# A change to a kernel

A Trainium2 kernel in raw Bass. Each change is traced through the code before it is run; then its result is given, and at the end why.

## The inputs

From the reference program:

~~~python
kernel_name = 'mk_gnn_ffn_d2_gnn_r8_2f459b'
~~~

The reference program's inputs, by name, type and shape:

~~~text
x: float32 [6250, 256]
src: int32 [200000]
dst: int32 [200000]
L0_gnn_W: float32 [256, 256]
L0_gnn_attn_l: float32 [4, 64]
L0_gnn_attn_r: float32 [4, 64]
L0_gnn_bias: float32 [256]
L0_ffn_gate_w: float32 [256, 8]
L0_ffn_gate_b: float32 [8]
L0_ffn_w1: float32 [8, 256, 1024]
L0_ffn_b1: float32 [8, 1024]
L0_ffn_w2: float32 [8, 1024, 256]
L0_ffn_b2: float32 [8, 256]
L1_gnn_W0: float32 [256, 256]
L1_gnn_b0: float32 [256]
L1_gnn_g0: float32 [256]
L1_gnn_bt0: float32 [256]
L1_gnn_W1: float32 [256, 256]
L1_gnn_b1: float32 [256]
L1_gnn_g1: float32 [256]
L1_gnn_bt1: float32 [256]
L1_ffn_Wr: float32 [256, 8]
L1_ffn_br: float32 [8]
L1_ffn_ln_g: float32 [8, 256]
L1_ffn_ln_b: float32 [8, 256]
L1_ffn_W1: float32 [8, 256, 1024]
L1_ffn_b1: float32 [8, 1024]
L1_ffn_W2: float32 [8, 1024, 256]
L1_ffn_b2: float32 [8, 256]
~~~

## The kernel

This version passes the check below. Parts that the changes do not touch are left out, as marked.

~~~python
import math
from contextlib import ExitStack
import numpy as np
import concourse.bass as bass
from concourse import mybir
F32 = mybir.dt.float32
I32 = mybir.dt.int32
BF16 = mybir.dt.bfloat16
F16 = mybir.dt.float16
F32R = mybir.dt.float32r
ALU = mybir.AluOpType
ACT = mybir.ActivationFunctionType
AX_X = mybir.AxisListType.X
RMAX = bass.bass_isa.ReduceOp.max
P = 128
D = 256
KC = D // P
N = 6250
NT = math.ceil(N / P)
LAST = N - (NT - 1) * P
TB = 7
# ... lines 22 to 24 left out
HEADS = 4
HD = D // HEADS
E = 200000
EB = 256
NB = math.ceil(E / EB)
NBP = NB + 2
UN = 16
GS = 8
# ... lines 33 to 42 stand in the diff
GW = D + HEADS
MW = GW + 1
# ... lines 45 to 59 left out
ARENA = 30720
VB = 2048
NVB = NBP * EB // VB
VT = math.ceil((N + (E - 1) // VB) / P)
# ... lines 64 to 69 left out
WG = math.ceil(NW / P)
UW = 4
UNITS = NW // UW
# ... lines 73 to 76 left out
BCOL = BK * P
OR = 16
PG = 4
LB = 8
KB = 2
AT = NT * P
# ... lines 83 to 88 left out
NC = NT // CT
CW = CT * P
assert NC * CT == NT and NC % 2 == 1
def wait(eng, sem, value):
    if isinstance(value, int) and value <= 0:
        return
    eng.wait_ge(sem, value)
def rolled(eng, count, body):
    body(0)
    with eng.Fori(1, count) as i:
        body(i)
class Chain:
    def __init__(self, eng, sem):
        self.eng, self.sem, self.n = eng, sem, 0
    def __call__(self, ins):
        self.n += 1
        ins.then_inc(self.sem, 1)
        self.eng.wait_ge(self.sem, self.n)
def build(nc, x, src, dst, g0_w, g0_al, g0_ar, g0_bias, f0_gw, f0_gb, f0_w1, f0_b1, f0_w2, f0_b2,
          g1_w0, g1_b0, g1_g0, g1_bt0, g1_w1, g1_b1, g1_g1, g1_bt1, f1_wr, f1_br, f1_lg, f1_lb,
          f1_w1, f1_b1, f1_w2, f1_b2, out):
    src_pad = nc.dram_tensor("src_pad", [NBP * EB], I32).ap()
# ... lines 111 to 116 stand in the diff
    edge_rows = nc.dram_tensor("edge_rows", [NKEPT * EB, AW], F32).ap()
    expert_flat = nc.dram_tensor("expert_in", [P * ZROW], F32).ap()
# ... lines 119 to 121 left out
    with ExitStack() as ctx:
        ctx.enter_context(nc.allow_non_contiguous_dma(reason="a few short index and bias loads"))
        def sb(name, shape, dt=F32):
            return ctx.enter_context(nc.sbuf_tensor(name, shape, dt))
        taken = []
        def sem(name):
            taken.append(nc.alloc_semaphore(name=name))
            return taken[-1]
# ... lines 130 to 133 left out
        psum_all = ctx.enter_context(nc.psum_tensor("banks", [P, 8 * 512], F32))
        psum = [psum_all[:, i * 512:(i + 1) * 512] for i in range(8)]
# ... lines 136 to 138 left out
        arena = sb("arena", [P, ARENA])
        used = [0]
        def room(width):
            used[0] += width
# ... lines 143 to 148 stand in the diff
        got = room(GS * 2 * AW).rearrange("p (u j n) -> p u j n", u=GS, j=2)
        msg = room(RB * 2 * AW).rearrange("p (u j n) -> p u j n", u=RB, j=2)
# ... lines 151 to 163 left out
        w2_sb = arena[:, 0:W2W].rearrange("p (e c d) -> p e c d", e=NE, c=FC)
        w1_ring = arena[:, W2W:W2W + 2 * KC * FF].rearrange("p (s c f) -> p s c f", s=2, c=KC)
# ... lines 166 to 172 stand in the diff
        wgcn_at = ARENA - KC * D
        lists_end = used[0]
# ... lines 175 to 180 left out
        iota_n = sb("iota_n", [P, P])
        rings = sb("rings", [P, TB * (D + AW)])
        y_ring = rings[:, 0:TB * D].rearrange("p (t d) -> p t d", t=TB)
# ... lines 184 to 190 stand in the diff
        y_out = rings[:, y_at:y_at + 2 * D].rearrange("p (s d) -> p s d", s=2)
        y_near = rings[:, y_at + 2 * D:y_at + 3 * D]
# ... lines 193 to 212 left out
        small = sb("small", [P, 64])
# ... lines 214 to 219 left out
        slot = sb("slot", [P, 4, NT], I32)
        number = sb("number", [P, NT])
# ... lines 222 to 228 stand in the diff
        ident16 = sb("ident16", [P, P], BF16)
        tri16 = sb("tri16", [P, P], BF16)
# ... lines 231 to 237 stand in the diff
            return a[:, bass.ds(v, 1)]
        k_c, k_x, k_pad, k_stats = sem("k_c"), sem("k_x"), sem("k_pad"), sem("k_stats")
        with nc.Block() as block:
# ... lines 241 to 267 left out
            def _(sp):
# ... lines 269 to 276 left out
                while done < rowsp:
                    n = min(P, rowsp - done)
                    lo = E + 4 * done
                    for to, c in ((src_pad, 0), (dst_pad, 4)):
                        sp.dma_start(to[lo:lo + 4 * n].rearrange("(a b) -> a b", b=4),
# ... lines 282 to 289 stand in the diff
            def tmp(width):
                at[0] += width
# ... lines 292 to 298 left out
            trow = both[0:1, 0:BCOL]
# ... lines 300 to 303 left out
            wnum, wlow, pstart = tmp(WG), tmp(WG), tmp(WG)
            pcol, wcol, ccol, lowcol, c4 = (tmp(BK) for _ in range(5))
# ... lines 306 to 312 stand in the diff
            tmp(GS * EB + GS * 2 * AW)
            msg_at = at[0]
# ... lines 315 to 319 left out
            ind = tmp(WG * BCOL // 2).bitcast(BF16).rearrange("p (g n) -> p g n", g=WG)
# ... lines 321 to 464 left out
                                                    ).then_inc(g_, 16)
                    pool.wait_ge(g_, 32 * BK)
# ... lines 467 to 472 stand in the diff
                    link(dve.tensor_tensor(by_pair(rel), by_pair(rel),
                                           lowcol.unsqueeze(2).broadcast_to([P, BK, CH]), ALU.subtract))
# ... lines 475 to 484 left out
                    mark["pairs"] = link.n
# ... lines 486 to 491 stand in the diff
                        dve.tensor_scalar((kcols16, bcols16)[a][:, k * P:(k + 1) * P], psum[n % 8][:, 0:P], 16384.0, None,
# ... lines 493 to 502 left out
                clear = sem("clear")
# ... lines 504 to 512 left out
                def fill_dve(dve):
                        dve.wait_ge(t_, 2 * BK)
                        for p in range(BP):
                            if p % LB == 0:
                                if p >= OR:
                                    dve.wait_ge(done, (p - OR + LB) // PG)
                                dve.tensor_tensor(oh_b[:, p // LB % (OR // LB), :, :], lanes16,
                                                  bcols16[:, p:p + LB].unsqueeze(1).broadcast_to([P, P, LB]), ALU.is_equal)
                            if p % KB == 0:
                                last = dve.tensor_tensor(oh_k[:, p // KB % (OR // KB), :, :], keys16,
                                                         kcols16[:, p:p + KB].unsqueeze(1).broadcast_to([P, KEYS, KB]),
                                                         ALU.is_equal)
                                if p % LB == LB - KB:
# ... lines 526 to 532 stand in the diff
                            if p % 16 == 0:
                                at_ = load_many(mybir.EngineType.PE, ptab, p, 16, 0, 7 * 512 + UNITS,
                                                "a bank masked to 7 << 9, in a leading step with a count of 1 to UNITS under it")
                            bank = at_[p % 16]
                            if p % PG == 0:
# ... lines 538 to 540 left out
                                if p % LB == 0:
                                    pe.wait_ge(hot, p // LB + 1)
# ... lines 543 to 550 left out
                def fill_act(act):
# ... lines 552 to 559 left out
                        for u in range(UNITS):
# ... lines 561 to 569 left out
                            if u + UR < UNITS:
                                act.wait_ge(copied, u + 1)
                                act.copy(unit(u), blank.unsqueeze(1).broadcast_to([P, UW, KEYS])).then_inc(zeroed, 1)
                            if j == 0 and t:
                                store(t - 1)
                        store(VT - 1)
# ... lines 576 to 600 stand in the diff
                    body(0)
# ... lines 602 to 611 stand in the diff
                            pool.indirect_dma_start(out=got[:, r, j, :], out_offset=None, in_=table0,
# ... lines 613 to 615 left out
                def fetch_edges(pool):
                        for n in range(NKEPT):
                            turn, r = divmod(n, GS)
                            i, k = divmod(n, len(KEPT))
                            wait(pool, s_st[r], 16 * turn)
# ... lines 621 to 628 left out
                def keep_sp(sp):
                        for n in range(NKEPT):
                            turn, r = divmod(n, GS)
                            sp.wait_ge(s_keep[r], 32 * (turn + 1))
                            sp.dma_start(edge_rows[n * EB:(n + 1) * EB, :].rearrange("(j p) d -> p j d", p=P),
                                         got[:, r, :, :]).then_inc(s_st[r], 16)
                        for r in range(GS):
                            sp.wait_ge(s_st[r], 16 * stores[r])
                def walk_sp(sp):
                        def load(i, u):
                            wait(sp, s_m, UN * i + u - GS + 1)
# ... lines 640 to 685 stand in the diff
                            wait(dve, s_den, UN * i + u - RB + 1)
                            dve.tensor_reduce(zsum, banks_e[u].rearrange("p j k h -> p j h k"), AX_X,
                                              ALU.add).then_inc(s_c, 1)
                        def score_left(i, u):
                            zsum = zt[:, u % RB, :, :]
                            dve.wait_ge(s_c, 2 * (UN * i + u) + 1)
                            if u in KEPT:
                                dve.wait_ge(s_ld[u], 16 * (i + 1))
                            else:
                                dve.wait_ge(s_g[u], 32 * (i + 1))
                            dve.tensor_tensor(zsum, zsum, got[:, u % GS, :, D:AW], ALU.add).then_inc(s_c, 1)
                        def score_max(i, u):
                            dve.wait_ge(s_c, 2 * (UN * i + u) + 2)
                            dve.tensor_tensor(zt[:, u % RB, :, 0:4], zt[:, u % RB, :, 0:4], zt[:, u % RB, :, 4:8],
# ... lines 700 to 788 stand in the diff
                    def _(dve):
# ... lines 790 to 813 left out
        cooked = acc_flat[:, 0:2 * PCH * EB].rearrange("p (a k e) -> p a k e", a=2, k=PCH)
# ... lines 815 to 820 left out
        trow = acc_flat[0:1, base + 8:base + 8 + PCOL]
        ind = acc_flat[:, base + 8 + PCOL:base + 8 + 2 * PCOL]
        trow2 = acc_flat[0:1, base + 8 + PCOL:base + 8 + PCOL + PAIRS + 4]
        b2 = base + 8 + 2 * PCOL
        pcol = acc_flat[:, b2:b2 + PCH]
        tcol = acc_flat[:, b2 + 8:b2 + 8 + PCH]
        bcol = acc_flat[:, b2 + 16:b2 + 16 + PCH]
# ... lines 828 to 834 stand in the diff
        zero_to = expert_flat[0:P * zspan].rearrange("(p c) -> p c", p=P)
        count_sp, count_rows, count_dve, count_pe, fetch_pairs, attend_and_count = count_plan()
        with nc.Block() as block:
            @block.sync
            def _(sp):
                sp.dma_start(last_i.rearrange("a (b c) -> a b c", c=1),
                             dst_pad.rearrange("(a b c) -> a b c", a=1, c=EB)[:, :, EB - 1:EB]).then_inc(q_in, 16)
# ... lines 842 to 844 left out
                sp.dma_start(xres[0:LAST, NT - 1, :], x[(NT - 1) * P:N, :]).then_inc(k_x, 16)
# ... lines 846 to 851 stand in the diff
                sp.wait_ge(k_x, 16 * ((NT - 1) // 8 + 1))
# ... lines 853 to 872 left out
            def _(dve):
# ... lines 874 to 887 left out
                dve.wait_ge(q_pe, 2)
                link(dve.tensor_copy(tcol, psum[2][:, 0:PCH]))
                link(dve.tensor_tensor(bcol, pcol, tcol, ALU.subtract))
                link(dve.tensor_scalar(bidx, bcol, float(NBP - 1), None, ALU.min))
                link(dve.tensor_scalar(lowcol, tcol, float(P), None, ALU.mult))
# ... lines 893 to 914 stand in the diff
                            n = (2 * k + a) * 2 + j
                            dve.wait_ge(q_pe, 3 + n)
                            dve.tensor_copy(to.rearrange("p (c j) -> p j c", j=2)[:, j, k * P:(k + 1) * P],
                                            psum[n % 8][:, 0:P]).then_inc(q_t, 1)
            @block.tensor
            def _(pe):
                pe.wait_ge(q_v, 1)
# ... lines 922 to 924 left out
                last.then_inc(q_pe, 1)
                pe.wait_ge(q_v, 6)
# ... lines 927 to 929 left out
                for h in range(2):
                    last = pe.matmul(psum[3 + h][0:1, 0:PCOL // 2], tile_one[0:NT, 0:1],
# ... lines 932 to 938 stand in the diff
                            n = (2 * k + a) * 2 + j
                            if n >= 8:
                                pe.wait_ge(q_t, n - 7)
                            pe.transpose(psum[n % 8][:, 0:P], cooked[:, a, k, j * P:(j + 1) * P],
                                         ident[:, :]).then_inc(q_pe, 1)
        def row_stats(tag, sync=None, landed=None, made=None):
            s_st, s_v, s_sq = sem(tag + "_st"), sem(tag + "_v"), sem(tag + "_sq")
# ... lines 946 to 975 left out
        def project(tag, width, w_sb, rows_of, evac, load, n_load, before=None, n_before=0, store=None, gather=None):
            s = {n: sem(tag + "_" + n) for n in ("w", "y", "t", "yt", "f", "e", "b", "q", "h", "n")}
# ... lines 978 to 1061 left out
                    def turn(i, u):
                        k = i * TB + u
                        pe.wait_ge(s["y"], k + 1)
                        wait(pe, s["yt"], k - 1)
                        for c in range(KC):
                            last = pe.transpose(psum[TURN[u]][:, c * P:(c + 1) * P],
                                                cols(y_ring[:, u, :], c), ident[:, :])
                        last.then_inc(s["t"], 1)
# ... lines 1070 to 1077 left out
                    def body(i):
                        for u in range(TB):
                            turn(i, u)
                            if u:
                                product(i, u - 1)
                            elif not (isinstance(i, int) and i == 0):
                                product(i - 1, TB - 1)
# ... lines 1085 to 1091 left out
                sem(tag + "_" + n) for n in ("bias", "pe", "v", "r", "c", "acc", "blank", "wiped",
                                             "k", "d", "s", "sq", "first", "mean", "clear"))
            wipe_to = expert_flat.rearrange("(p i j c) -> p i j c", p=P, i=VT // 2, j=4)
            s_a = [sem(f"{tag}_a{c}") for c in range(NC)]
            o_cv, o_used, o_h = (sem(tag + "_" + n) for n in ("cv", "used", "h"))
# ... lines 1097 to 1102 left out
            def steps(eng, body):
                body(0)
                body(1)
                with eng.Fori(2, half) as i:
                    body(i)
# ... lines 1108 to 1154 left out
                    def body(i):
                        for u in range(2):
                            tile(i, u)
# ... lines 1158 to 1161 left out
                    def widen(t, u, c):
                        act.wait_ge(s_a[c], 16 * t + 16)
                        wait(act, o_used, NC * t + c - 1)
                        w = (u + c) % 2
                        act.copy(a_wide[:, w * CW:(w + 1) * CW], a_ring[:, c, :]).then_inc(o_cv, 1)
# ... lines 1167 to 1174 left out
                    def body(i):
                        for u in range(2):
                            t = 2 * i + u
                            early = isinstance(t, int)
                            for c in range(NC):
                                widen(t, u, c)
                                if c == 1 and not (early and t < 1):
                                    upper_sum(t - 1, 1 - u)
                                if c == 5 and not (early and t < 2):
                                    squares_of(t - 2, u)
# ... lines 1185 to 1247 left out
        def own_peaks():
# ... lines 1249 to 1256 left out
            with nc.Block() as block:
# ... lines 1258 to 1273 left out
                def _(dve):
                    def pair(n, own_, t):
                        at = [1]
                        def link(ins):
                            ins.then_inc(f_v, 1)
                            at[0] += 1
                            dve.wait_ge(f_v, ops * n + at[0])
# ... lines 1281 to 1300 left out
                    with dve.If(is_wide(dve)):
# ... lines 1302 to 1304 left out
                        with dve.Fori(0, STEPS) as i:
                            for w in range(UN // 4):
                                word = dve.value_load(tpack[0:1, bass.ds(UN // 4 * i + w, 1)],
                                                      min_val=0, max_val=(1 << 24) - 1)
# ... lines 1309 to 1312 left out
                def _(pe):
                    with pe.If(is_wide(pe)):
                        with pe.Fori(0, PAIRS) as n:
                            pe.wait_ge(f_v, ops * n + 4 + 2 * HEADS)
                            for j in range(2):
# ... lines 1318 to 1324 stand in the diff
                sp.dma_start(attn[:, a, :], v.rearrange("h d -> (h d)").partition_broadcast(P)).then_inc(s, 16)
        def build_gat(dve, s):
# ... lines 1327 to 1482 left out
                sem(tag + "_" + n) for n in ("w", "w2", "keep", "y", "t", "yt", "f", "v", "a", "hit", "pre", "row",
                                             "slot", "bn", "var", "root", "ln"))
# ... lines 1485 to 1523 left out
                    def weights(e):
                        sp.dma_start(w2_sb[:, e, :, :], w2[e].rearrange("(c k) d -> k c d", c=FC)).then_inc(s_w2, 16)
# ... lines 1526 to 1593 left out
                    def turn(t):
                        g, u = divmod(t, TB)
                        pe.wait_ge(s_y, t + 1)
                        wait(pe, s_yt, t - 2)
                        for c in range(KC):
                            last = pe.transpose(cols(psum[t % 3], c), cols(gate_rows(g, u), c), ident[:, :])
                        last.then_inc(s_t, 1)
# ... lines 1601 to 1784 left out
                sem(tag + "_" + n) for n in ("w", "b", "bt", "t", "x", "h", "hm", "y", "yo", "go", "p", "c", "k"))
# ... lines 1786 to 1794 left out
            def steps(eng, body):
                body(0)
                with eng.Fori(1, half - 1) as i:
                    body(i)
                body(half - 1)
# ... lines 1800 to 1812 left out
                    def load(k, u):
                        r = sp.value_load(tile_r[0:1, bass.ds(k, 1)], min_val=0, max_val=NE * RT1)
                        wait(sp, s_p, k - 1)
                        sp.dma_start(x_in[:, u, :], expert_in[bass.ds(r * P, P), :]).then_inc(s_in[u], 16)
# ... lines 1817 to 1825 left out
                    def body(i):
                        for u in range(2):
                            k = 2 * i + u
                            if not (isinstance(k, int) and k + 2 >= tiles):
                                load(k + 2, u)
                                load_w1(k + 2, u)
# ... lines 1832 to 1877 left out
                        def link(ins):
                            ins.then_inc(s_c, 1)
                            at[0] += 1
                            dve.wait_ge(s_c, links * k + at[0])
# ... lines 1882 to 1907 left out
                    def body(i):
                        for u in range(2):
                            k = 2 * i + u
                            if not last_(k):
                                rows_in(k + 1, 1 - u)
                            if not first(k):
                                rows_out(k - 1, 1 - u)
                            if not last_(k):
                                keep(k + 1, 1 - u)
# ... lines 1917 to 1944 left out
                    def turn(k, u):
                        pe.wait_ge(s_in[u], 8 * (k - u) + 16)
                        wait(pe, s_x, k - 1)
                        for c in range(KC):
                            last = pe.transpose(cols(psum[4 + u], c), cols(x_in[:, u, :], c), ident[:, :])
                        last.then_inc(s_t, 1)
# ... lines 1951 to 1973 left out
                    def body(i):
                        for u in range(2):
                            k = 2 * i + u
                            e = None if first(k) else expert(k - 1)
                            layer1(k, u)
                            if not last_(k):
                                turn(k + 1, 1 - u)
                            if not first(k):
                                layer2(k - 1, 1 - u, e)
# ... lines 1983 to 1985 left out
            def load(sp, s):
                sp.dma_start(wgcn, w.rearrange("(c k) n -> k c n", c=KC)).then_inc(s, 16)
# ... lines 1988 to 2006 left out
            s_m, s_v, s_sq = (sem(tag + "_" + n) for n in ("m", "v", "sq"))
# ... lines 2008 to 2074 left out
~~~

## The check

Each version is built for the chip and then run in the instruction-level simulator with its race detector on. The run must end, and the outputs must be finite and agree with the reference within bounds. A version can fail by a data race, a semaphore race, a deadlock, NaN or inf, wrong values, a read of memory that it has not written, or a refusal by the build. The simulator fills memory that was never written with NaN and refuses most reads of bytes that still belong to an earlier tile.

## Change 1, to the kernel above

~~~diff
--- before.py
+++ after.py
@@ -33,10 +33,13 @@
 RB = 4
 PAIRS = math.ceil((NB + NT - 1) / UN) * UN
 STEPS = PAIRS // UN
+HALF = PAIRS // 2
+TR = 8
+NS = 4
 KEPT = (0, 2, 5, 7, 9, 12, 14)
 LIVE = tuple(u for u in range(UN) if u not in KEPT)
 NKEPT = len(KEPT) * STEPS
-assert UN % GS == 0 and GS % RB == 0
+assert UN % GS == 0 and GS % RB == 0 and UN % (2 * NS) == 0
 PCH = math.ceil(PAIRS / P)
 PCOL = PCH * P
 AW = 264
@@ -111,6 +114,7 @@
     dst_pad = nc.dram_tensor("dst_pad", [NBP * EB], I32).ap()
     src_cols = nc.dram_tensor("src_cols", [P, PCOL * 2], I32).ap()
     dst_cols = nc.dram_tensor("dst_cols", [P, PCOL * 2], F32).ap()
+    near_rows = nc.dram_tensor("near_rows", [PAIRS * EB], F16).ap()
     table0 = nc.dram_tensor("table0", [NT * P, AW], F32).ap()
     counts = nc.dram_tensor("counts", [VT * P, AT], F16).ap()
     x_kept = nc.dram_tensor("x_kept", [(NT + 1) * P, D], F32).ap()
@@ -143,6 +147,7 @@
             return arena[:, used[0] - width:used[0]]
         acc_flat = room(NT * AW)
         acc = acc_flat.rearrange("p (t d) -> p t d", t=NT)
+        acc_x = room(AW)
         src_sb = room(PCOL * 2).bitcast(I32)
         dst_sb = room(PCOL * 2)
         onehot = room(GS * EB).rearrange("p (u j n) -> p u j n", u=GS, j=2)
@@ -166,7 +171,7 @@
         b2_bc = arena[:, W2W + 2 * KC * FF:W2W + 2 * KC * FF + NE * D]
         send_at = W2W + 2 * KC * FF + NE * D
         assert send_at + 2 * 2 * TB * RW <= ARENA
-        zeros_at = NT * AW + 4 * PCOL + GS * EB + 2 * GS * AW + 2 * RB * AW + P
+        zeros_at = (NT + 1) * AW + 4 * PCOL + GS * EB + 2 * GS * AW + 2 * RB * AW + P
         parts = nc.alloc_sbuf_tensor_at("parts", [P, NT * 2 * D], F32R, offset=arena_at).ap()
         ring_at = NT * 2 * D
         a_ring = arena[:, ring_at:ring_at + AT // 2].bitcast(F16).rearrange("p (c n) -> p c n", c=NC)
@@ -184,7 +189,8 @@
         yt_ring = sb("yt_ring", [P, 3, D])
         stage_flat = rings[:, TB * D:]
         stage = stage_flat.rearrange("p (t d) -> p t d", t=TB)
-        onehot_t = stage_flat[:, 0:RB * P].bitcast(BF16).rearrange("p (u j n) -> p u j n", u=RB, j=2)
+        onehot_t = stage_flat[:, 0:TR * P].bitcast(BF16).rearrange("p (u e) -> p u e", u=TR)
+        near_bc = dst_sb[:, 0:NS * EB].bitcast(F16).rearrange("p (s u e) -> p s u e", s=NS, u=2)
         hmid = rings[:, 0:2 * FF].rearrange("p (s c n) -> p s c n", s=2, c=FC)
         x_in = rings[:, 2 * FF:2 * FF + 2 * RW].rearrange("p (s d) -> p s d", s=2)
         y_at = 2 * FF + 2 * RW
@@ -222,7 +228,8 @@
         aside = sb("aside", [P, 1])
         idx_ring = sb("idx_ring", [P, 2 * GS], I32)
         tpack = sb("tpack", [1, PAIRS // 4], I32)
-        tpack3 = sb("tpack3", [1, PAIRS // 4], I32)
+        tpack_acc = sb("tpack_acc", [1, PAIRS // 4], I32)
+        fresh = sb("fresh", [1, STEPS], I32)
         tile_e = sb("tile_e", [1, P], I32)
         tile_r = sb("tile_r", [1, P], I32)
         real_of = sb("real_of", [P, 2, VT])
@@ -231,7 +238,7 @@
         all16 = sb("all16", [P, P], BF16)
         wide = sb("wide", [1, 1], I32)
         def pair_of(i, u):
-            return UN * i + u
+            return UN // 2 * i + u // 2 + HALF * (u % 2)
         def cols(a, c):
             return a[:, c * P:(c + 1) * P]
         def own(a, v):
@@ -282,8 +289,8 @@
                                      idx_ring[0:n, c:c + 4]).then_inc(k_pad, 16)
                     done += n
                 sp.wait_ge(k_pad, 16 * (2 + 2 * math.ceil(rowsp / P)))
-        q_in, q_c, q_pe, q_g, q_t, q_o, q_v, q_z, q_zero = (sem(n) for n in
-            ("q_in", "q_c", "q_pe", "q_g", "q_t", "q_o", "q_v", "q_z", "q_zero"))
+        q_in, q_c, q_pe, q_g, q_t, q_o, q_v, q_z, q_zero, q_near, q_rows = (sem(n) for n in
+            ("q_in", "q_c", "q_pe", "q_g", "q_t", "q_o", "q_v", "q_z", "q_zero", "q_near", "q_rows"))
         HB = NBP // 2
         def count_plan():
             at = [0]
@@ -306,7 +313,7 @@
             cidx, c4_i = tmp(BK).bitcast(I32), tmp(BK).bitcast(I32)
             kiota = tmp(KEYS)
             assert at[0] <= NT * AW
-            at[0] = NT * AW + 4 * PCOL
+            at[0] = (NT + 1) * AW + 4 * PCOL
             onehot_at = at[0]
             onehot16 = onehot.rearrange("p u j n -> p (u j n)").bitcast(BF16).rearrange(
                 "p (u j n w) -> p u j n w", u=GS, j=2, w=2)
@@ -467,6 +474,26 @@
             def attend():
                 v_, pe_, t_ = (sem("cook_" + n) for n in ("v", "pe", "t"))
                 mark = {}
+                tag, gw, mw = "gat_walk", AW, MW
+                s_oh, s_t, s_b, s_z, s_w, s_den, s_m, s_a, s_acc, s_c, s_one, s_low, s_up, s_near, s_lanes = (
+                    sem(tag + "_" + n) for n in ("oh", "t", "b", "z", "w", "den", "m", "a", "acc", "c", "one", "low", "up",
+                                                 "near", "lanes"))
+                s_row = [sem(f"{tag}_row{r}") for r in range(NS)]
+                s_g = {u: sem(f"{tag}_g{u}") for u in LIVE}
+                s_ld = {u: sem(f"{tag}_ld{u}") for u in KEPT}
+                s_keep = [sem(f"{tag}_keep{r}") for r in range(GS)]
+                s_st = [sem(f"{tag}_st{r}") for r in range(GS)]
+                stores = [len(range(r, NKEPT, GS)) for r in range(GS)]
+                near16 = rings[:, 0:PCOL].bitcast(F16)
+                pair_lanes = rings[:, PCOL:PCOL + P].bitcast(F16).rearrange("p (n j) -> p n j", j=2)
+                hot16 = rings[:, PCOL + P:PCOL + P + RB * P].bitcast(BF16).rearrange("p (r n j) -> p r n j", r=RB, j=2)
+                assert PCOL + P + RB * P <= TB * D
+                zt = small[:, :].rearrange("p (u j h) -> p u j h", u=RB, j=2)
+                banks_e = [psum[2 + u % 2][:, 0:48].rearrange("p (j k h) -> p j k h", j=2, k=3) for u in range(UN)]
+                banks_a = [psum[4 + 2 * (u % 2)] for u in range(UN)]
+                mark_at = [(4 + u % 2) * 512 + 511 for u in range(UN)]
+                banks_w = [psum[u % 2][:, 0:2 * HEADS].rearrange("p (j h) -> p j h", j=2) for u in range(UN)]
+                assert mw < 512
                 def cook_dve(dve):
                     link = Chain(dve, v_)
                     link(dve.tensor_copy(rel, dst_i))
@@ -486,6 +513,7 @@
                     link(dve.memset(blank, 0.0))
                     link(dve.tensor_copy(keys16, kiota.unsqueeze(2).broadcast_to([P, KEYS, KB])))
                     mark["cooked"] = link.n
+                    dve.tensor_scalar(near16, dst_sb, 16384.0, None, ALU.min).then_inc(s_near, 1)
                     for n in range(2 * BK):
                         k, a = n // 2, n % 2
                         dve.wait_ge(pe_, 1 + n)
@@ -526,7 +554,7 @@
                                     last.then_inc(hot, 1)
                         dve.wait_ge(done, BP // PG)
                         dve.wait_ge(copied, UNITS)
-                        dve.memset(acc_flat[:, AT:], 0.0).then_inc(clear, 1)
+                        dve.memset(arena[:, AT:(NT + 1) * AW], 0.0).then_inc(clear, 1)
                 def fill_pe(pe):
                         pe.wait_ge(v_, mark["cooked"])
                         for p in range(BP):
@@ -576,25 +604,6 @@
                         for u in range(2):
                             act.wait_ge(stored[u], 16 * (VT // 2))
                         act.copy(acc_flat[:, 0:AT], blank[:, 0:1].broadcast_to([P, AT])).then_inc(clear, 1)
-                tag, gw, mw = "gat_walk", AW, MW
-                s_oh, s_t, s_ht, s_b, s_z, s_w, s_den, s_m, s_a, s_acc, s_c, s_one, s_low, s_up, s_near = (
-                    sem(tag + "_" + n) for n in ("oh", "t", "ht", "b", "z", "w", "den", "m", "a", "acc", "c", "one", "low", "up",
-                                                 "near"))
-                s_g = {u: sem(f"{tag}_g{u}") for u in LIVE}
-                s_ld = {u: sem(f"{tag}_ld{u}") for u in KEPT}
-                s_keep = [sem(f"{tag}_keep{r}") for r in range(GS)]
-                s_st = [sem(f"{tag}_st{r}") for r in range(GS)]
-                stores = [len(range(r, NKEPT, GS)) for r in range(GS)]
-                near16 = rings[:, 0:PCOL].bitcast(F16)
-                pair_lanes = rings[:, PCOL:PCOL + P].bitcast(F16).rearrange("p (n j) -> p n j", j=2)
-                hot16 = rings[:, PCOL + P:PCOL + P + RB * P].bitcast(BF16).rearrange("p (r n j) -> p r n j", r=RB, j=2)
-                assert PCOL + P + RB * P <= TB * D
-                zt = small[:, :].rearrange("p (u j h) -> p u j h", u=RB, j=2)
-                banks_t = [psum[u % 2][:, 0:EB] for u in range(UN)]
-                banks_e = [psum[2 + u % 2][:, 0:48].rearrange("p (j k h) -> p j k h", j=2, k=3) for u in range(UN)]
-                banks_a = [psum[4 + u % RB] for u in range(UN)]
-                banks_w = [psum[4 + u % RB][:, 512 - 2 * HEADS:512].rearrange("p (j h) -> p j h", j=2) for u in range(UN)]
-                assert mw + 2 * HEADS <= 512
                 def final(i):
                     return isinstance(i, int) and i == STEPS - 1
                 def steps(eng, body):
@@ -602,10 +611,10 @@
                     with eng.Fori(1, STEPS - 1) as i:
                         body(i)
                     body(STEPS - 1)
-                def tiles_of(eng, i, kind, table):
+                def tiles_of(eng, first, n, kind, table):
                     words = nc.values_load_multi_w_load_instructions(
-                        table[0:1, bass.ds(i * (UN // 4), UN // 4)], engines=(kind,), min_val=0, max_val=(1 << 24) - 1,
-                        skip_runtime_bounds_check_because="four tile numbers, each a count of at most NT - 1, in six bits each")[1]
+                        table[0:1, bass.ds(first, n)], engines=(kind,), min_val=0, max_val=(1 << 24) - 1,
+                        skip_runtime_bounds_check_because="four tile numbers, each a count of at most NT, in six bits each")[1]
                     return lambda u: eng.snap((words[u // 4] // (1 << (6 * (u % 4)))) % 64)
                 def fetch(pool, r, pair, landed):
                         for j in range(2):
@@ -640,46 +649,68 @@
                             row = (len(KEPT) * i + KEPT.index(u)) * EB
                             sp.dma_start(got[:, u % GS, :, :], edge_rows[bass.ds(row, EB), :].rearrange(
                                 "(j p) d -> p j d", p=P)).then_inc(s_ld[u], 16)
-                        rolled(sp, STEPS, lambda i: [load(i, u) for u in KEPT])
+                        def load_row(i, v):
+                            wait(sp, s_t, UN * i + 2 * (v - NS) + 2)
+                            at_ = (UN // 2 * i + v) * 2 * EB
+                            sp.dma_start(near_bc[:, v % NS, :, :].rearrange("p u e -> p (u e)"),
+                                         near_rows[bass.ds(at_, 2 * EB)].partition_broadcast(P)).then_inc(s_row[v % NS], 16)
+                        sp.wait_ge(s_near, 1)
+                        for v in range(2):
+                            load_row(0, v)
+                        def body(i):
+                            for u in range(UN):
+                                if u % 2 == 0 and (u + 4 < UN or not final(i)):
+                                    v = u // 2 + 2
+                                    load_row(i + v // (UN // 2), v % (UN // 2))
+                                if u in KEPT:
+                                    load(i, u)
+                        steps(sp, body)
                 def walk_act(act):
-                        def copy_onehot(i, u):
-                            act.wait_ge(s_t, UN * i + u + 1)
-                            act.copy(onehot_t[:, u % RB, :, :].rearrange("p j n -> p (j n)"), banks_t[u]).then_inc(s_ht, 1)
                         def widen(i, u):
                             n = UN * i + u
                             act.wait_ge(s_oh, n + 1)
                             wait(act, s_a, n - GS + 1)
                             act.copy(onehot[:, u % GS, :, :], hot16[:, u % RB, :, :].rearrange("p n j -> p j n")).then_inc(s_up, 1)
                         def weights(i, u):
+                            n = UN * i + u
                             z = zt[:, u % RB, :, 0:4]
-                            act.wait_ge(s_z, UN * i + u + 1)
+                            act.wait_ge(s_z, n + 1)
                             act.activation(z, z, ACT.Relu, scale=-1.0).then_inc(s_low, 1)
-                            act.wait_ge(s_low, UN * i + u + 1)
-                            wait(act, s_acc, UN * i + u - RB + 1)
+                            act.wait_ge(s_low, n + 1)
                             act.activation(banks_w[u], z, ACT.Exp, scale=-1.0).then_inc(s_w, 1)
+                            wait(act, s_a, n - RB + 1)
                             act.activation(msg[:, u % RB, :, D:GW], z, ACT.Exp, scale=-1.0).then_inc(s_den, 1)
-                        for u in range(3):
+                        def collect(i, u, t):
+                            n = UN * i + u
+                            act.wait_ge(s_a, n + 1)
+                            wait(act, s_acc, n)
+                            act.copy(arena[:, bass.ds(t * AW, mw)], banks_a[u][:, 0:mw]).then_inc(s_acc, 1)
+                        for u in range(RB):
                             widen(0, u)
-                            copy_onehot(0, u)
-                        widen(0, 3)
-                        weights(0, 0)
+                        for u in range(2):
+                            weights(0, u)
+                        act.wait_ge(clear, 2)
                         def body(i):
+                            tile = tiles_of(act, i * (UN // 4), UN // 4, mybir.EngineType.Activation, tpack_acc)
                             for u in range(UN):
-                                if u + 1 < UN or not final(i):
-                                    weights(i + (u + 1) // UN, (u + 1) % UN)
-                                if u + 3 < UN or not final(i):
-                                    copy_onehot(i + (u + 3) // UN, (u + 3) % UN)
+                                if u + 2 < UN or not final(i):
+                                    weights(i + (u + 2) // UN, (u + 2) % UN)
                                 if u + RB < UN or not final(i):
                                     widen(i + (u + RB) // UN, (u + RB) % UN)
+                                collect(i, u, tile(u))
                         steps(act, body)
                 def walk_dve(dve):
                         def make_onehot(i, u):
-                            n = UN * i + u
-                            wait(dve, s_t, n - RB + 1)
-                            wait(dve, s_up, n - RB + 1)
+                            wait(dve, s_up, UN * i + u - RB + 1)
                             dve.tensor_tensor(hot16[:, u % RB, :, :], pair_lanes,
                                               near16[:, bass.ds(2 * pair_of(i, u), 2)].unsqueeze(1).broadcast_to([P, P, 2]),
                                               ALU.is_equal).then_inc(s_oh, 1)
+                        def make_turned(i, u):
+                            v = u // 2
+                            dve.wait_ge(s_row[v % NS], 16 * (UN // 2 // NS * i + v // NS + 1))
+                            wait(dve, s_b, UN * i + u - TR + 1)
+                            dve.tensor_scalar(onehot_t[:, u % TR, :], near_bc[:, v % NS, u % 2, :], number[:, 0:1], None,
+                                              ALU.is_equal).then_inc(s_t, 1)
                         def score_sum(i, u):
                             zsum = zt[:, u % RB, :, :]
                             dve.wait_ge(s_b, UN * i + u + 1)
@@ -700,89 +731,78 @@
                                               ALU.max).then_inc(s_z, 1)
                         def messages(i, u):
                             dve.wait_ge(s_w, UN * i + u + 1)
+                            wait(dve, s_a, UN * i + u - RB + 1)
                             dve.tensor_tensor(
                                 msg[:, u % RB, :, 0:D].rearrange("p j (h d) -> p j h d", h=HEADS),
                                 got[:, u % GS, :, 0:D].rearrange("p j (h d) -> p j h d", h=HEADS),
                                 banks_w[u].unsqueeze(3).broadcast_to([P, 2, HEADS, HD]),
                                 ALU.mult).then_inc(s_m, 1)
-                        def collect(i, u, t):
-                            n = UN * i + u
-                            dve.wait_ge(s_a, n + 1)
-                            wait(dve, s_acc, n)
-                            cell = arena[:, bass.ds(t * AW, mw)]
-                            dve.tensor_tensor(cell, cell, banks_a[u][:, 0:mw], ALU.add).then_inc(s_acc, 1)
                         dve.memset(msg[:, :, :, GW:AW], 1.0).then_inc(s_one, 1)
-                        dve.tensor_scalar(near16, dst_sb, 16384.0, None, ALU.min).then_inc(s_near, 1)
-                        dve.tensor_copy(pair_lanes, iota_n[:, :].unsqueeze(2).broadcast_to([P, P, 2])).then_inc(s_near, 1)
-                        dve.wait_ge(s_near, 2)
-                        for u in range(RB + 1):
-                            make_onehot(0, u)
-                        for u in range(2):
+                        dve.tensor_copy(pair_lanes, iota_n[:, :].unsqueeze(2).broadcast_to([P, P, 2])).then_inc(s_lanes, 1)
+                        dve.wait_ge(s_lanes, 1)
+                        for u in range(TR - 2):
+                            make_turned(0, u)
+                            if u < RB + 1:
+                                make_onehot(0, u)
+                        for u in range(3):
                             score_sum(0, u)
                             score_left(0, u)
                             score_max(0, u)
                         messages(0, 0)
-                        dve.wait_ge(clear, 2)
                         def body(i):
-                            tile = tiles_of(dve, i, mybir.EngineType.DVE, tpack)
                             for u in range(UN):
-                                two = (u + 2 < UN or not final(i)) and (i + (u + 2) // UN, (u + 2) % UN)
-                                one = (u + 1 < UN or not final(i)) and (i + (u + 1) // UN, (u + 1) % UN)
-                                if two:
-                                    score_sum(*two)
-                                if one:
-                                    messages(*one)
-                                if two:
-                                    score_left(*two)
+                                ahead = (u + 3 < UN or not final(i)) and (i + (u + 3) // UN, (u + 3) % UN)
+                                if ahead:
+                                    score_sum(*ahead)
+                                if u + 1 < UN or not final(i):
+                                    messages(i + (u + 1) // UN, (u + 1) % UN)
+                                if ahead:
+                                    score_left(*ahead)
                                 if u + RB + 1 < UN or not final(i):
                                     make_onehot(i + (u + RB + 1) // UN, (u + RB + 1) % UN)
-                                if two:
-                                    score_max(*two)
-                                collect(i, u, tile(u))
+                                if ahead:
+                                    score_max(*ahead)
+                                if u + TR - 2 < UN or not final(i):
+                                    make_turned(i + (u + TR - 2) // UN, (u + TR - 2) % UN)
                         steps(dve, body)
+                        dve.wait_ge(s_acc, PAIRS)
+                        shared = dve.value_load(tpack[0:1, PAIRS // 4 - 1:PAIRS // 4], min_val=0, max_val=(1 << 24) - 1)
+                        cell = arena[:, bass.ds(dve.snap((shared // (1 << 12)) % 64) * AW, mw)]
+                        dve.tensor_tensor(cell, cell, acc_x[:, 0:mw], ALU.add)
                 def walk_pe(pe):
-                        def turn(i, u):
-                            pe.wait_ge(s_oh, UN * i + u + 1)
-                            wait(pe, s_ht, UN * i + u - 1)
-                            for j in range(2):
-                                last = pe.matmul(banks_t[u][:, j * P:(j + 1) * P], hot16[:, u % RB, :, j], ident16[:, :],
-                                                 start=True, stop=True)
-                            last.then_inc(s_t, 1)
                         def spread(i, u, t):
-                            pe.wait_ge(s_ht, UN * i + u + 1)
+                            pe.wait_ge(s_t, UN * i + u + 1)
                             wait(pe, s_z, UN * i + u - 1)
                             for j in range(2):
                                 last = pe.matmul(banks_e[u][:, j, :, :].rearrange("p k h -> p (k h)"),
-                                                 onehot_t[:, u % RB, j, :],
+                                                 onehot_t[:, u % TR, j * P:(j + 1) * P],
                                                  arena16[:, bass.ds(t * 24 + parts_at, 24)], start=True, stop=True)
                             last.then_inc(s_b, 1)
-                        def add_up(i, u):
+                        def add_up(i, u, other):
                             n = UN * i + u
                             pe.wait_ge(s_m, n + 1)
                             pe.wait_ge(s_den, n + 1)
                             pe.wait_ge(s_up, n + 1)
-                            wait(pe, s_acc, n - RB + 1)
+                            wait(pe, s_acc, n - 1)
+                            pe.matmul(psum_all[:, bass.ds(other * 512 + mark_at[u], 1)], ident16[:, :], ident16[:, 0:1],
+                                      start=True, stop=True, skip_group_check=True)
                             for j in range(2):
                                 last = pe.matmul(banks_a[u][:, 0:mw], onehot[:, u % GS, j, :], msg[:, u % RB, j, 0:mw],
-                                                 start=(j == 0), stop=(j == 1))
+                                                 start=False, stop=False, skip_group_check=True)
                             last.then_inc(s_a, 1)
                         pe.wait_ge(copied, UNITS)
                         pe.wait_ge(s_one, 1)
                         early = pe.value_load(tpack[0:1, 0:1], min_val=0, max_val=(1 << 24) - 1)
-                        for u in range(2):
-                            turn(0, u)
-                        for u in range(3):
+                        for u in range(4):
                             spread(0, u, pe.snap((early // (1 << (6 * u))) % 64))
-                            if u < 2:
-                                turn(0, u + 2)
                         def body(i):
-                            tile = tiles_of(pe, i, mybir.EngineType.PE, tpack3)
+                            some = UN // 4 - (1 if final(i) else 0)
+                            tile = tiles_of(pe, i * (UN // 4) + 1, some, mybir.EngineType.PE, tpack)
+                            flags = pe.value_load(fresh[0:1, bass.ds(i, 1)], min_val=0, max_val=(1 << UN) - 1)
                             for u in range(UN):
-                                add_up(i, u)
+                                add_up(i, u, pe.snap((flags // (1 << u)) % 2))
                                 if u + 4 < UN or not final(i):
-                                    turn(i + (u + 4) // UN, (u + 4) % UN)
-                                if u + 3 < UN or not final(i):
-                                    spread(i + (u + 3) // UN, (u + 3) % UN, tile(u))
+                                    spread(i + (u + 4) // UN, (u + 4) % UN, tile(u))
                         steps(pe, body)
                 with nc.Block() as block:
                     @block.vector
@@ -828,7 +848,12 @@
         bidx = acc_flat[:, b2 + 24:b2 + 24 + PCH].bitcast(I32)
         lowcol = acc_flat[:, b2 + 32:b2 + 32 + PCH]
         packed = acc_flat[0:1, b2 + 64:b2 + 64 + PAIRS // 4]
-        assert b2 + 64 + PAIRS // 4 <= AT
+        same = acc_flat[0:1, b2 + 64 + PAIRS // 4:b2 + 64 + PAIRS // 4 + PAIRS]
+        assert b2 + 64 + PAIRS // 4 + PAIRS <= AT + P * LB // 2
+        near_st = ind.bitcast(F16).rearrange("p (k e) -> p k e", k=PCH)
+        listed = {}
+        edges = sorted({*range(0, PAIRS, P), HALF, PAIRS})
+        row_cuts = [(lo, hi, lo // P, lo // HALF) for lo, hi in zip(edges, edges[1:])]
         zeros = arena[:, zeros_at:zeros_at + TB * D]
         zspan = (NE * RT0 + 1) * RW
         zcuts = [(lo, min(TB * D, zspan - lo)) for lo in range(0, zspan, TB * D)]
@@ -846,6 +871,12 @@
                 sp.wait_ge(q_z, 1)
                 for lo, n in zcuts:
                     sp.dma_start(zero_to[:, lo:lo + n], zeros[:, 0:n]).then_inc(q_zero, 16)
+                walked = near_rows.rearrange("(q s e) -> s q e", s=2, e=EB)
+                for lo, hi, k, stream in row_cuts:
+                    sp.wait_ge(q_near, k + 1)
+                    first = lo - stream * HALF
+                    sp.dma_start(walked[stream, first:first + hi - lo, :],
+                                 near_st[lo - k * P:hi - k * P, k, :]).then_inc(q_rows, 16)
                 sp.wait_ge(q_t, 4 * PCH)
                 sp.dma_start(src_cols, src_sb).then_inc(q_o, 16)
                 sp.dma_start(dst_cols, dst_sb).then_inc(q_o, 16)
@@ -893,22 +924,47 @@
                 for h in range(2):
                     link(dve.tensor_copy(trow[:, h * (PCOL // 2):(h + 1) * (PCOL // 2)],
                                          psum[3 + h][0:1, 0:PCOL // 2]))
-                link(dve.memset(trow2[:, PAIRS:PAIRS + 4], 0.0))
-                link(dve.tensor_copy(trow2[:, 0:PAIRS], trow[:, 0:PAIRS]))
-                for table, lo in ((tpack, 0), (tpack3, 3)):
-                    four = trow2[:, lo:lo + PAIRS].rearrange("p (s u) -> p u s", u=4)
+                by_stream = trow2[:, 0:PAIRS].rearrange("p (q s) -> p s q", s=2)
+                four = trow2[:, 0:PAIRS].rearrange("p (s u) -> p u s", u=4)
+                def pack(table):
                     link(dve.scalar_tensor_tensor(out=packed, in0=four[:, 3, :], scalar=64.0, in1=four[:, 2, :],
                                                   op0=ALU.mult, op1=ALU.add))
                     link(dve.scalar_tensor_tensor(out=packed, in0=packed, scalar=64.0, in1=four[:, 1, :],
                                                   op0=ALU.mult, op1=ALU.add))
                     link(dve.scalar_tensor_tensor(out=table[0:1, :], in0=packed, scalar=64.0, in1=four[:, 0, :],
                                                   op0=ALU.mult, op1=ALU.add))
+                for k in range(2):
+                    link(dve.tensor_copy(by_stream[:, k, :], trow[:, k * HALF:(k + 1) * HALF]))
+                pack(tpack)
+                own_ = trow[:, HALF:PAIRS]
+                link(dve.tensor_scalar(same[:, 0:HALF], own_, trow[:, HALF - 1:HALF], None, ALU.is_equal))
+                link(dve.scalar_tensor_tensor(out=same[:, 0:HALF], in0=own_, scalar=-float(NT), in1=same[:, 0:HALF],
+                                              op0=ALU.add, op1=ALU.mult))
+                link(dve.tensor_tensor(by_stream[:, 1, :], own_, same[:, 0:HALF], ALU.subtract))
+                pack(tpack_acc)
+                link(dve.tensor_tensor(same[:, 1:PAIRS], trow[:, 1:PAIRS], trow[:, 0:PAIRS - 1], ALU.is_equal))
+                link(dve.memset(same[:, 0:1], 0.0))
+                link(dve.memset(same[:, HALF:HALF + 1], 0.0))
+                link(dve.scalar_tensor_tensor(out=trow2[:, 0:HALF], in0=same[:, HALF:PAIRS], scalar=-2.0, in1=same[:, 0:HALF],
+                                              op0=ALU.mult, op1=ALU.add))
+                half, wide_, now, then = HALF, 4.0, trow2, same
+                while half > STEPS:
+                    pair = now[:, 0:half].rearrange("p (n k) -> p k n", k=2)
+                    half //= 2
+                    link(dve.scalar_tensor_tensor(out=then[:, 0:half], in0=pair[:, 1, :], scalar=wide_, in1=pair[:, 0, :],
+                                                  op0=ALU.mult, op1=ALU.add))
+                    wide_, now, then = wide_ * wide_, then, now
+                assert half == STEPS
+                link(dve.tensor_scalar(fresh[0:1, :], now[:, 0:STEPS], float(2 * (4 ** (UN // 2) - 1) // 3), None, ALU.add))
+                listed["q_v"] = link.n
                 count_dve(dve)
                 dve.wait_ge(q_g, 16 * 2 * PCH)
                 for k in range(PCH):
                     dve.tensor_copy(cooked[:, 0, k, :], raw[:, 0, k, :]).then_inc(q_v, 1)
                     dve.tensor_scalar(cooked[:, 1, k, :], raw[:, 1, k, :], lowcol[:, k:k + 1], None,
                                       ALU.subtract).then_inc(q_v, 1)
+                    dve.wait_ge(q_v, listed["q_v"] + 2 * k + 2)
+                    dve.tensor_scalar(near_st[:, k, :], cooked[:, 1, k, :], 16384.0, 1.0, ALU.min, ALU.add).then_inc(q_near, 1)
                 for k in range(PCH):
                     for a, to in enumerate((src_sb, dst_sb)):
                         for j in range(2):
@@ -932,7 +988,7 @@
                                      ind[0:NT, h * (PCOL // 2):(h + 1) * (PCOL // 2)], start=True, stop=True)
                 last.then_inc(q_pe, 1)
                 count_pe(pe)
-                pe.wait_ge(q_v, 15 + 1 + 4 + 2 * PCH)
+                pe.wait_ge(q_v, listed["q_v"] + 2 * PCH)
                 for k in range(PCH):
                     for a in range(2):
                         for j in range(2):
@@ -1318,7 +1374,8 @@
                                 for h in range(HEADS):
                                     last = pe.transpose(cols(psum[j], h), masked[:, j, h, :], ident[:, :])
                             last.then_inc(f_t, 1)
-        row_stats("ln0", lambda sp: (sp.wait_ge(q_zero, 16 * len(zcuts)), sp.wait_ge(q_o, 32)), None, k_stats)
+        row_stats("ln0", lambda sp: (sp.wait_ge(q_zero, 16 * len(zcuts)), sp.wait_ge(q_o, 32),
+                                      sp.wait_ge(q_rows, 16 * len(row_cuts))), None, k_stats)
         def load_gat(sp, s):
             sp.dma_start(wraw, g0_w.rearrange("(c k) n -> k c n", c=KC)).then_inc(s, 16)
             for a, v in enumerate((g0_al, g0_ar)):
~~~

### Trace

1. Hunks in order.
- Constants: `HALF`, `TR`, `NS`, one assert.
- DRAM: `near_rows`.
- Arena: `acc_x` after `acc_flat`; `zeros_at` moves by AW.
- Views: `onehot_t` becomes an 8-slot ring in `stage_flat`; `near_bc` is laid over `dst_sb`.
- SBUF: `tpack3` becomes `tpack_acc`; `fresh` is added.
- `pair_of` interleaves two streams.
- Semaphores `q_near`, `q_rows`, `s_lanes`, `s_row` are added and `s_ht` goes.
- `near16` moves into `cook_dve`; the clear memset reaches `acc_x`.
- Banks: weights in 0/1, scores in 2/3, sums in 4 and 6, marks in 4, 5, 6.
- `walk_sp` loads near rows; `walk_act` takes `collect`; `walk_dve` makes turned one-hots and scores three ahead; `walk_pe` drops `turn` and adds a mark matmul.
- List block: `same`, `near_st`, the packing and `fresh`; row DMAs; `row_stats` waits for `q_rows`.

2. Sizes. NB = 782, NT = 49, so PAIRS = 832, STEPS = 52, HALF = 416, PCH = 7, PCOL = 896. `near_bc` takes 1024 of 1792 words in `dst_sb`. `onehot_t` takes 1024 of 1848 words. `zeros` ends at 25296 + 1792 = 27088, below 30720. `near_st` is 1792 halves, 7 by 256. These fit. The base of the `same` row and the tmp buffers next to it are left out.

3. Do the rows in DRAM match the walk? `walked` puts stream s, position q at row 2q + s. The cuts are 0, 128, 256, 384, 416, 512, 640, 768, 832; cut (416, 512) has k = 3 and stream 1. `pair_of(i, u)` is 8i + u//2 + 416(u%2), so walk index 16i + u is that row. `load_row` starts at (8i+v)·512. They agree. The `1.0` added in `near_st` has to match `number[:, 0:1]`, whose fill is left out.

4. `fresh`. `same[0]` and `same[416]` are zeroed, and the fold halves 416, 208, 104, 52 with factors 4, 16, 256. The constant is 43690 = 0xAAAA, so even bits are "same" and odd bits are "not same". Even u: `mark_at` is in bank 4, so a fresh pair marks bank 4 and a repeated one bank 5. Odd u: a fresh pair gives 1 and bank 6, a repeated one bank 5. Sums are in banks 4 and 6. The Trainium skill's PSUM page says that a first matmul clears the written bits of its whole bank on the quadrants it writes, and that later ones overwrite where the bit is clear. Thus the two `start=False` matmuls start a new sum or continue one as intended.

5. The shared tile. Stream 1 pairs with the last tile of stream 0 get NT in `tpack_acc`, so they land in `acc_x`. The final add takes bits 12 to 17 of the last word, position 830, which is stream 0's pair 415. `memset(arena[:, AT:(NT + 1) * AW], 0.0)` covers an unshared case. It closes.

6. Row ring. Slot v%4 is reloaded after `s_t` reaches 16i + 2(v−4) + 2. First trip: rows 0 to 3 load freely, v = 4 needs 2, v = 7 needs 8. Middle: v = 0 of step 1 needs 10. Last: `u + 4 < UN` stops at v = 7. `s_row` expects 16(2i + v//4 + 1), two loads per slot per step. `make_turned` at DVE step b makes b + 6, and SP reaches its row having needed `s_m` of about b − 6. No cycle. SP first waits `s_near`, so `dst_sb` has been read for `near16`.

7. Turned ring and PE. `make_turned(n)` needs `s_b` ≥ n − 7, the reader eight back. `spread(n)` needs `s_z` ≥ n − 1. In the prologue, spread 3 needs two maxima, which DVE makes from spreads 0 and 1. `add_up(n)` needs `s_acc` ≥ n − 1, so the collect of n − 2, on the same bank, has ended before the mark. That part holds.

8. Readers of `banks_w`. Banks alternate between 0 and 1, so `weights(n)` overwrites what `messages(n-2)` reads. What orders the write after that read? The old wait on `s_acc` before the first Exp is gone. The new `wait(act, s_a, n - RB + 1)` stands after that Exp and concerns pair n − 4. Only `act.wait_ge(s_z, n + 1)` and the `s_low` wait stand before the write.

9. Can `s_z` carry it? In the body, DVE step b issues `score_sum(b+3)`, `messages(b+1)`, then `score_max(b+3)`. Hence the increment for n = b + 3 follows `messages(n-2)` on a strict FIFO engine. For n = 3, `messages(1)` comes first. For n = 20, `messages(18)` does. The steady state is ordered.

10. The prologue is different. `for u in range(3)` issues all three `score_max`, and only then `messages(0, 0)`. `s_z` = 3 is therefore reached before `messages(0)`. ACT's prologue does `weights(0)` and `weights(1)`, waits `clear` (already raised by the fill), and body(0) begins with `weights(2)`. That waits `s_z` ≥ 3, runs Relu, waits its own `s_low` ≥ 3 and writes `banks_w[2]`, which is `psum[0][:, 0:8]`.

11. Does anything else put `messages(0)` first? `messages(0)` is the first to raise `s_m`; ACT does not wait on `s_m`. The `s_a` wait for n = 2 is 2 − 3 = −1 and is skipped, and `collect(0)`, which would need `add_up(0)` and so `s_m`, comes after `weights(2)`. `widen(0..3)` hang on `s_oh` only. So there is no path from the read to the write.

12. Timing. `messages(0)` streams 512 elements per partition from `got` and `psum[0]`, over 500 ns at 0.96 GHz. After the same `s_z` event ACT runs two short activations, near 200 ns each by the Trainium skill's ScalarE page. The Exp can write bank 0 while VectorE still reads it. The PSUM page counts ScalarE against VectorE on one bank and quadrant as a collision, and the bytes are the same as well.

13. Remaining places. `msg` and `onehot` reuse are held by `s_a`; `zt` reuse by `s_den`; `near16` is read after a wait on a later DVE instruction, `s_lanes`. Free space and semaphore totals are in unseen lines.

14. Weighing. The unordered pair `messages(0)` and `weights(2)` on `psum[0]` exists on every run, in the first trip, ahead of any output comparison. A wrong `number` base or a space refusal would rest on unseen lines. The forecast is a data race reported on bank 0.

Verdict before the run: it fails with a data race (chance of passing: 10 in 100).

### Result

The version failed with a data race.

~~~text
PsumBankConflict: PSUM bank conflict (core 0): Activation WRITE(banks) and the earlier DVE READ(banks) both use PSUM bank 0, partitions 0-31, and nothing orders them: the earlier instruction is DVE instruction #1998 and engine Activation is only synchronized with DVE instructions through #1997.
Prior Instruction I-5796 : DVE TensorTensor wait:S[gat_walk_w]>=1 out=[dt.float32@arena_set+23056:[[30720, 128], [264, 2], [1, 256]]] in=[dt.float32@arena_set+18832:[[30720, 128], [264, 2], [1, 256]], dt.float32@banks_set:[[4096, 128], [1, 8], [0, 64]]] op=AluOpType.mult  update:S[gat_walk_m]++1
Current Instruction I-38273 : ACT Activation wait:S[gat_walk_low]>=3 out=[dt.float32@banks_set:[[4096, 128], [1, 8]]] in=[dt.float32@small_set+32:[[64, 128], [8, 2], [1, 4]], 0, -1, 0] func=ActivationFunctionType.Exp  update:S[gat_walk_w]++1
~~~

## Trying a fix

Steps 10 and 11 found it: the DVE read of instruction #1998 is `messages(0, 0)`, which raises `gat_walk_m`, and the Activation Exp behind `gat_walk_low` >= 3 is `weights(0, 2)`. All three `score_max` calls precede the read, hence "through #1997". `messages` must precede the third `score_max`, as in `body`.

~~~diff
--- before.py
+++ after.py
@@ -747,7 +747,8 @@
                         for u in range(3):
                             score_sum(0, u)
+                            if u == 2:
+                                messages(0, 0)
                             score_left(0, u)
                             score_max(0, u)
-                        messages(0, 0)
                         def body(i):
                             for u in range(UN):
~~~

The third increment of `s_z` now comes from a VectorE instruction behind `messages(0, 0)`, so the Exp of `weights(0, 2)` is ordered after the read; later pairs already have this order. `messages(0, 0)` needs only `s_w` >= 1, which the first score supplies, so no cycle arises, and no count changes. The remaining risk is a fault that the early stop hid, such as the earlier write of `near16` into `rings` or a wrong `number` base in left-out lines. Chance of passing: 80 in 100.

The patched version passed the check.

The run confirms that the prologue order was the fault and that no further fault stops the check; the patched version was not run on a chip. The patch cures it by giving the prologue the order that `body` already has, and adds no semaphore. In return `score_left(0, 2)` and `score_max(0, 2)` now stand behind `messages(0, 0)` and its wait on `s_w`. The `near16` and `number` risks were guesses at left-out lines.

## Why change 1 failed

The Trainium skill's PSUM page gives the rule: two engines must not touch one bank and quadrant unordered. By that page a chip raises a collision, and the reader mostly gets wrong data when the two overlap; not run. Before the change each pair had one of four banks, and `wait(act, s_acc, UN * i + u - RB + 1)` stood before the Exp that writes the bank.

The trace in hindsight. The forecast was right, by the reported cause. Step 10 decided it, and step 11 shut the other paths. Recounted and holding: PAIRS 832, `zeros` ending at 27088, constant 43690, and 512 elements in the multiply, about 533 ns at 0.96 GHz, against two activations near 193 ns each. Steps 3 and 13 left the fill of `number`, free space and the semaphore total to lines not printed. The patched version moves one call, so its pass settles those for the build and the simulator. Step 12's overlap in time is an estimate, not run.

To carry over. When a ring in PSUM or SBUF shrinks and a semaphore of another step is left to order its reuse, run the prologue by hand as well as the loop: a prologue that issues several producers ahead of the first reader can raise that semaphore before the reader has run.
